# A change to a kernel

A Trainium2 kernel in raw Bass. Each change is traced through the code before it is run; then its result is given, and at the end why.

## The inputs

From the reference program:

~~~python
kernel_name = 'mk_cond_resid_d4_seqx_r4_1d0675'
~~~

The reference program's inputs, by name, type and shape:

~~~text
x: float32 [32, 256, 256]
cond_512: float32 [32, 128]
L0_cond_down_project: float32 [256, 64]
L0_cond_down_gamma: float32 [128, 64]
L0_cond_down_beta: float32 [128, 64]
L0_cond_up_project: float32 [64, 256]
L0_cond_up_gamma: float32 [128, 256]
L0_cond_up_beta: float32 [128, 256]
L1_cond_weight: float32 [256, 256]
L1_cond_bias: float32 [256]
L1_cond_affine_w: float32 [256, 128]
L1_cond_affine_b: float32 [256]
L2_cond_k_aff_w: float32 [256, 128]
L2_cond_k_aff_b: float32 [256]
L2_cond_k_w: float32 [256, 256]
L2_cond_k_b: float32 [256]
L2_cond_o_aff_w: float32 [256, 128]
L2_cond_o_aff_b: float32 [256]
L2_cond_o_w: float32 [256, 256]
L2_cond_o_b: float32 [256]
L3_cond_W_dec: float32 [128, 7710]
L3_cond_b_dec: float32 [7710]
L3_cond_V: float32 [30, 256]
~~~

## The kernel

This version passes the check below. Parts that the changes do not touch are left out, as marked.

~~~python
from contextlib import ExitStack
import numpy as np
import concourse.bass as bass
from concourse import mybir
F32 = mybir.dt.float32
ALU = mybir.AluOpType
ACT = mybir.ActivationFunctionType
AX = mybir.AxisListType
P = 128
C = 2
H, DH = 16, 16
G = 8
NG = 32
NQ = 4
NC = 4
CLAMP = 256.0
EPS = 1e-8
SETUP = 11392
UNROLL = 6
PA_STYLE1, PA_STYLEK, PA_DEMOD1, PA_N = 0, 2, 4, 6
PB_STYLEO, PB_DEMODO, PB_ULAST, PB_U = 0, 2, 4, 5
def build(nc, xT, condT, from_cond, w3T, columns, dproj, uproj, kb, wdec, bdec, bdec_last, vmat, ident, outT):
    B, _, _, S = xT.shape
    D = C * P
    HID = uproj.shape[0]
    K = vmat.shape[0]
    CD = condT.shape[0]
    GAIN = float(np.float32(1.0) / np.sqrt(CD).astype(np.float32))
    SCALE = 1.0 / float(np.sqrt(DH))
    KP = HID // 2 + 2
    PB_N = PB_U + C * KP
    NROW = 2 * HID + 2 * D + D
    R_DG, R_DB, R_UG, R_UB, R_DK = 0, HID, 2 * HID, 2 * HID + D, 2 * HID + 2 * D
    W = C * S
    assert W == 512 and S == 2 * P and D == H * DH
    with ExitStack() as ctx:
        def sb(name, shape, dt=F32):
            return ctx.enter_context(nc.sbuf_tensor(name, shape, dt))
        def psum(name):
            return ctx.enter_context(nc.psum_tensor(name, [P, W], F32))
        def sem(name):
            return ctx.enter_context(nc.semaphore(name))
        rows_dram = nc.dram_tensor("rows_dram", [B, NROW], F32).ap()
# ... lines 44 to 60 left out
        x1, y1, yc = sb("x1", [P, W]), sb("y1", [P, W]), sb("yc", [P, W])
        x2 = sb("x2", [P, UNROLL, W])
        kx = sb("kx", [P, W])
        ct, km = sb("ct", [P, W]), sb("km", [P, 2 * W])
# ... lines 65 to 83 left out
        def setup_columns(at, n):
            return su[:, at:at + n * C * B].rearrange("p (n c b) -> p n c b", n=n, c=C)
# ... lines 86 to 92 left out
        ps_g = ctx.enter_context(nc.psum_tensor("ps_g", [P, 4, W], F32))
        ps_s, ps_a, ps_t, ps_l = (ps_g[:, n, :] for n in range(4))
        ps_p = ps_t
        LOW, LOWP = slice(HID, HID + K), slice(HID, HID + KP)
# ... lines 97 to 120 left out
        def after(eng, s, b, per=1):
            if isinstance(b, int) and b < 0:
                return
            eng.wait_ge(s, (b + 1) * per if per > 1 else b + 1)
        def pair_count(b, par):
            return (b - par) * 8 + 16
        def quarters_count(b, slot):
            return (b - slot) * (8 * NQ) + 16 * NQ
        N_SMALL = 7
# ... lines 130 to 132 left out
        FIRST, LAST = 8, 26
        assert (LAST - FIRST) % UNROLL == 0 and LAST + 5 < B
        def has(b):
            return not isinstance(b, int) or 0 <= b < B
        def steps(eng, step):
            for i in range(-4, FIRST):
                step(i, i % UNROLL)
            with eng.Fori(FIRST, LAST - UNROLL + 1, UNROLL) as i:
                for j in range(UNROLL):
                    step(i + j, (FIRST + j) % UNROLL)
            for i in range(LAST, B + 2):
                step(i, i % UNROLL)
        block = ctx.enter_context(nc.Block())
        @block.sync
# ... lines 147 to 168 left out
            def keys_to_diagonal(b, slot):
                after(sp, ct_ready, b)
                after(sp, s_done, b - 2)
                for q in range(NQ):
                    sp.dma_start(bk[32 * q:32 * q + 32, slot, q, :], ct[32 * q:32 * q + 32, :]).then_inc(bk_in[slot], 16)
            def values_to_rows(b, slot):
                after(sp, vt_ready, b)
                if b >= 2:
                    sp.wait_ge(bv_in[slot], quarters_count(b - 2, slot))
                for a in range(2):
                    for n in range(2):
                        sp.dma_start(vx[n:P:2, slot, a * D:(a + 1) * D], vt[a:P:2, slot, n * D:(n + 1) * D]).then_inc(vx_in[slot], 16)
            def values_to_diagonal(b, slot):
                sp.wait_ge(vx_in[slot], quarters_count(b, slot))
                after(sp, av_done, b - 2)
                for q in range(NQ):
                    sp.dma_start(bv[32 * q:32 * q + 32, slot, q, :], vx[32 * q:32 * q + 32, slot, :]).then_inc(bv_in[slot], 16)
# ... lines 186 to 195 left out
        def _(pe):
# ... lines 197 to 216 left out
            def second_scales():
                pe.wait_ge(su_act, SA_ROWS)
                pe.matmul(ps_g[:, 2, 0:2 * HID], second, gbd, start=True, stop=True)
                pe.matmul(ps_l, second, gbu, start=True, stop=True).then_inc(su_pe, 1)
            def first_key_demodulations():
                pe.wait_ge(su_dve, SU_ROWS)
                for b in range(2):
                    mm = pe.matmul(ps_g[:, 0, b * D:(b + 1) * D], idn[0:B, b:b + 1].to_broadcast([B, P]), rows[:, R_DK:R_DK + D],
                                   start=True, stop=True)
                mm.then_inc(su_pe, 1)
            def variances(out, n, sq):
                for o in range(C):
                    for c in range(C):
                        mm = pe.matmul(out[:, o * B:(o + 1) * B], sq[:, c * D + o * P:c * D + (o + 1) * P], sty2[:, n, c, :],
                                       start=(c == 0), stop=(c == C - 1), skip_group_check=True)
                mm.then_inc(su_pe, 1)
            def decoder(part):
                pe.wait_ge(ld_wdec[part // 2], 16)
                c, k0 = part // 2, (part % 2) * (K // 2)
                after(pe, dec_turned, part - 2)
                of_feature = wds[:, c * P * K:(c + 1) * P * K].rearrange("p (q f k) -> p q k f", q=4, k=K)
                for q in range(4):
                    mm = pe.matmul(ps_g[32 * q:32 * q + 32, 1 + part % 2 * 2, 0:K // 2 * 32], cond[:, :],
                                   of_feature[:, q, k0:k0 + K // 2, :], start=True, stop=True, skip_group_check=True)
                mm.then_inc(dec_done, 1)
            def decoder_last():
                pe.matmul(ps_h[LOW, 0:B], wds[:, D * K:(D + 1) * K], cond[:, :], start=True, stop=True,
                          skip_group_check=True).then_inc(su_pe, 1)
            def last_row(b):
                return min(b, B - 1) if isinstance(b, int) else b
            def down_and_l3_in(b, par, b3, slot):
                if has(b):
# ... lines 249 to 266 left out
            def up_and_l3_out(b, b3):
                if has(b):
                    after(pe, wu_ready, b)
                    after(pe, hid_ready, b)
                    after(pe, x1_ready, b - 1)
                if has(b3):
                    after(pe, rr_ready, b3)
                    after(pe, xo_ready, b3 - 1)
                for c in range(C):
                    if has(b):
                        mm = pe.matmul(ps_f[:, c * S:(c + 1) * S], wu[:, c * P:(c + 1) * P], hid[:, :],
                                       start=True, stop=True, skip_group_check=True)
                        if c == C - 1:
                            mm.then_inc(up_done, 1)
                    if has(b3):
                        mm = pe.matmul(ps_l[:, c * S:(c + 1) * S], vms[LOWP, c * P:(c + 1) * P], rr[LOWP, :],
                                       start=True, stop=True, skip_group_check=True)
                        if c == C - 1:
                            mm.then_inc(l3_done, 1)
            def l1(b):
                after(pe, w1_ready, b)
                after(pe, x1_ready, b)
                after(pe, y1_ready, b - 1)
                for o in range(C):
                    for c in range(C):
                        mm = pe.matmul(ps_1[:, o * S:(o + 1) * S], w1[:, c, o * P:(o + 1) * P],
                                       x1[:, c * S:(c + 1) * S], start=(c == 0), stop=(c == C - 1),
                                       skip_group_check=True)
                mm.then_inc(l1_done, 1)
            def key(b, slot, par):
                after(pe, wk_ready, b)
                after(pe, x2_ready, b)
                after(pe, kx_ready, b - 1)
                after(pe, z_ready, b - 4)
                for a in range(2):
                    for c in range(C):
                        mm = pe.matmul(ps_k[:, a * D:(a + 1) * D], x2[:, slot, c * S + a * P:c * S + (a + 1) * P],
                                       wk[:, par, c, :], start=(c == 0), stop=(c == C - 1), skip_group_check=True)
                mm.then_inc(key_done, 1)
            def scores(b, slot):
                after(pe, km_ready, b)
                pe.wait_ge(bk_in[slot], quarters_count(b, slot))
                after(pe, sd_ready, b - 1)
                out = ps_s.rearrange("p (m q r j) -> p m r q j", q=NQ, r=2, j=H)
                for m in range(NC):
                    for r in range(2):
                        for c in range(NC):
                            g = r * 16 + c * NC + m
                            mm = pe.matmul(out[32 * c:32 * c + 32, m, r], km[:, 2 * H * g:2 * H * (g + 1)],
                                           bk[:, slot, :, H * g:H * g + H], start=True, stop=True, skip_group_check=True)
                mm.then_inc(s_done, 1)
            def turn_probs(b):
                after(pe, pr_ready, b)
                after(pe, ot_ready, b - 1)
                for n in range(W // P):
                    mm = pe.transpose(ps_p[:, n * P:(n + 1) * P], pr[:, n * P:(n + 1) * P], idn[:, :])
                mm.then_inc(p_done, 1)
            def attend(b, slot):
                pe.wait_ge(bv_in[slot], quarters_count(b, slot))
                after(pe, am_ready, b)
                after(pe, on_ready, b - 1)
                for m in range(NC):
                    for a in range(2):
                        for c in range(NC):
                            g = m * 8 + c * 2 + a
                            v = a * 16 + c * NC + m
                            at = (m * 2 + a) * NQ * DH
                            mm = pe.matmul(ps_a[32 * c:32 * c + 32, at:at + NQ * DH], am[:, 2 * H * g:2 * H * (g + 1)],
                                           bv[:, slot, :, DH * v:DH * v + DH], start=True, stop=True, skip_group_check=True)
                mm.then_inc(av_done, 1)
            def turn(b):
                after(pe, on_ready, b)
                after(pe, am_ready, b)
                for c in range(C):
                    tokens = ps_t[:, c * S:(c + 1) * S].rearrange("p (t r m) -> p r m t", t=G, r=2)
                    for r in range(2):
                        mm = pe.transpose(tokens[:, r], on[:, r * D + c * P:r * D + (c + 1) * P], idn[:, :])
                mm.then_inc(t_done, 1)
            def out_proj(b, par):
                after(pe, wo_ready, b)
                after(pe, ot_ready, b)
                after(pe, z_ready, b - 1)
                after(pe, kx_ready, last_row(b + 3))
                for o in range(C):
                    for c in range(C):
                        mm = pe.matmul(ps_o[:, o * S:(o + 1) * S], wo[:, par, c, o * P:(o + 1) * P],
                                       ot[:, c * S:(c + 1) * S], start=(c == 0), stop=(c == C - 1),
                                       skip_group_check=True)
                mm.then_inc(o_done, 1)
            def fill(i, j):
                down_and_l3_in(i + 4, j % 2, i - 2, j % 2)
                if i == -4:
                    variances(ps_k, 0, x2[:, 0, :])
                up_and_l3_out(i + 4, i - 2)
                if has(i + 1):
                    scores(i + 1, (j + 1) % 2)
                if has(i + 3):
                    key(i + 3, (j + 3) % UNROLL, (j + 1) % 2)
                if i == -4:
                    second_scales()
                l1(i + 4)
                if i == -4:
                    first_key_demodulations()
                    pe.wait_ge(bc1_ready, 2)
                    variances(ps_l, 2, x2[:, 1, :])
                if has(i + 1):
                    decoder(0)
                    decoder(1)
                    decoder_last()
                    turn_probs(i + 1)
            def step(i, j):
                if i == B:
                    out_proj(i - 1, (j + 1) % 2)
                if i == 2:
                    pe.wait_ge(su_dve, SU_LAST)
                if has(i + 4) or has(i - 2):
                    down_and_l3_in(i + 4, j % 2, i - 2, j % 2)
                if has(i + 1):
                    scores(i + 1, (j + 1) % 2)
                if i == 0:
                    decoder(2)
                    decoder(3)
                    pe.wait_ge(dec_turned, 3)
                if has(i):
                    attend(i, j % 2)
                if has(i + 4) or has(i - 2):
                    up_and_l3_out(i + 4, i - 2)
                if has(i - 1) and i < B:
                    out_proj(i - 1, (j + 1) % 2)
                if has(i):
                    turn(i)
                if has(i + 4):
                    l1(i + 4)
                if has(i + 3):
                    key(i + 3, (j + 3) % UNROLL, (j + 1) % 2)
                if has(i + 1):
                    turn_probs(i + 1)
            for i in range(-4, 0):
                fill(i, i % UNROLL)
            for i in range(0, B + 2):
                step(i, i % UNROLL)
        @block.scalar
        def _(act):
            act.dma_start(fcs[:, 3 * D:], from_cond[:, 3 * D:]).then_inc(ld_gamma, 16)
            act.wait_ge(ld_w3, 16)
            act.activation(x3[:, 0, :], wks[:, :, :].rearrange("p c d -> p (c d)"), ACT.Square).then_inc(su_act, 1)
            act.activation(x2[:, 0, :], w1s[:, :, :].rearrange("p c d -> p (c d)"), ACT.Square)
            act.activation(x2[:, 1, :], wos[:, :, :].rearrange("p c d -> p (c d)"), ACT.Square).then_inc(su_act, 1)
            act.dma_start(wds[:, 0:P * K], wdec[:, 0:P * K]).then_inc(ld_wdec[0], 16)
            act.wait_ge(su_pe, SP_BC0)
            act.copy(bc[:, 0, 0:2 * HID], ps_f[:, 0:2 * HID])
            act.copy(bc[:, 0, R_UG:R_UG + 2 * D], ps_1[:, :]).then_inc(bc0_ready, 1)
            act.wait_ge(su_dve, SU_VARK)
            act.activation(rk1[:, :], rk0[:, :], ACT.Sqrt).then_inc(su_act, 1)
            act.wait_ge(su_pe, SP_ROWS)
            act.copy(rows[:, 0:2 * HID], ps_g[0:B, 1, 0:2 * HID])
            act.copy(rows[:, R_UG:R_UG + 2 * D], ps_g[0:B, 2, :]).then_inc(su_act, 1)
            def put_styles():
                act.wait_ge(su_dve, SU_STY)
                act.copy(pa_all[:, :, PA_STYLE1:PA_STYLE1 + 2].rearrange("p b c -> p c b"), sty[:, 0, :, :])
                act.copy(pa_all[:, :, PA_STYLEK:PA_STYLEK + 2].rearrange("p b c -> p c b"), sty[:, 1, :, :])
                act.copy(pb_all[:, :, PB_STYLEO:PB_STYLEO + 2].rearrange("p b c -> p c b"), sty[:, 2, :, :]).then_inc(su_act, 1)
                act.wait_ge(su_act, SA_STY)
                act.copy(pa[:, 0:PA_DEMOD1], pa_all[:, 0, 0:PA_DEMOD1]).then_inc(su_act, 1)
            def put_demodulation():
                act.wait_ge(su_dve, SU_DEMOD1)
                act.copy(pa[:, PA_DEMOD1:], pa_all[:, 0, PA_DEMOD1:]).then_inc(pa_ready, 1)
            def root(n, su):
                act.wait_ge(su_dve, su)
                act.activation(dt1[:, n, :, :], dem[:, n, :, :], ACT.Sqrt).then_inc(su_act, 1)
            def load_x(b, par):
                after(act, x1_ready, b - 2)
                act.dma_start(xin[:, par, :], xT[bass.ds(b, 1), :, :, :].rearrange("o p c s -> p (o c s)")).then_inc(x_in[par], 16)
            def load_bc(b, par):
                after(act, wk_ready, b - 2)
                after(act, wd_ready, b - 2)
                after(act, wu_ready, b - 2)
                act.dma_start(bc[:, par, :], rows_dram[bass.ds(b, 1), :].to_broadcast([P, NROW])).then_inc(bc_in[par], 16)
            def store(b, par):
                after(act, xo_ready, b)
                act.dma_start(outT[bass.ds(b, 1), :, :, :].rearrange("o p c s -> p (o c s)"), xo[par]).then_inc(out_st[par], 16)
            def pair_keys(b):
                if isinstance(b, int) and b == 0:
                    act.wait_ge(su_dve, SU_PAIR)
                after(act, ct_ready, b)
                after(act, s_done, b - 1)
                for x in range(2):
                    ins = act.activation(km[:, :].rearrange("p (u x h) -> p x u h", x=2, h=H)[:, x], ct[:, :].rearrange("p (u h) -> p u h", h=H), ACT.Copy, scale=pair[:, x:x + 1])
                ins.then_inc(km_ready, 1)
            def make_w1(b):
                after(act, wk_ready, b - 1)
                after(act, y1_ready, b - 1)
                if isinstance(b, int) and b == 0:
                    act.wait_ge(su_act, SA_PA0)
                else:
                    act.copy(pa[:, :], pa_all[:, bass.ds(b, 1), :].rearrange("p o n -> p (o n)")).then_inc(pa_ready, 1)
                    after(act, pa_ready, b)
                after(act, l1_done, b - 1)
                for c in range(C):
                    ins = act.activation(w1[:, c, :], w1s[:, c, :], ACT.Copy, scale=pa[:, PA_STYLE1 + c:PA_STYLE1 + c + 1])
                ins.then_inc(w1_ready, 1)
            def make_wo(b, par):
                if isinstance(b, int) and b == 0:
                    act.wait_ge(dec_out, 1)
                    act.wait_ge(su_dve, SU_DEMODO)
                after(act, r_done, b - 2)
                after(act, rr_ready, b - 2)
                act.copy(pb[:, par, :], pb_all[:, bass.ds(b, 1), :].rearrange("p o n -> p (o n)")).then_inc(pb_ready, 1)
                after(act, pb_ready, b)
                after(act, o_done, b - 2)
                for c in range(C):
                    ins = act.activation(wo[:, par, c, :], wos[:, c, :], ACT.Copy, scale=pb[:, par, PB_STYLEO + c:PB_STYLEO + c + 1])
                ins.then_inc(wo_ready, 1)
            def relu(b):
                after(act, down_done, b)
                after(act, up_done, b - 1)
                act.activation(hid[:, :], ps_h[0:HID, 0:S], ACT.Relu).then_inc(hid_ready, 1)
            def y(b):
                after(act, l1_done, b)
                after(act, pa_ready, b)
                after(act, yc_ready, b - 1)
                for c in range(C):
                    ins = act.activation(y1[:, c * S:(c + 1) * S], ps_1[:, c * S:(c + 1) * S], ACT.Identity,
                                         scale=pa[:, PA_DEMOD1 + c:PA_DEMOD1 + c + 1], bias=b1s[:, c:c + 1])
                ins.then_inc(y1_ready, 1)
            def take_probs(b):
                after(act, p_done, b)
                after(act, av_done, b - 1)
                for x in range(2):
                    ins = act.activation(am[:, :].rearrange("p (u x h) -> p x u h", x=2, h=H)[:, x], ps_p.rearrange("p (u h) -> p u h", h=H), ACT.Copy, scale=pair[:, x:x + 1])
                ins.then_inc(am_ready, 1)
            def exp(b):
                after(act, sd_ready, b)
                after(act, pr_ready, b - 1)
                after(act, sum_ready, b - 1)
                act.activation(ex, sc, ACT.Exp, scale=SCALE).then_inc(ex_ready, 1)
            def take_turned(b):
                after(act, t_done, b)
                after(act, o_done, b - 1)
                act.copy(ot, ps_t).then_inc(ot_ready, 1)
            def z(b, par):
                after(act, o_done, b)
                after(act, x3_ready, b - 1)
                for c in range(C):
                    ins = act.activation(zz[:, c * S:(c + 1) * S], ps_o[:, c * S:(c + 1) * S], ACT.Identity,
                                         scale=pb[:, par, PB_DEMODO + c:PB_DEMODO + c + 1], bias=obs[:, c:c + 1])
                ins.then_inc(z_ready, 1)
            def r(b, par):
                after(act, r_done, b)
                after(act, l3_done, b - 1)
                act.activation(rr[LOWP, :], ps_h[LOWP, 0:S], ACT.Identity, bias=pb[LOWP, par, PB_ULAST:PB_ULAST + 1]).then_inc(rr_ready, 1)
            def loads(b, par):
                if has(b) and (not isinstance(b, int) or b >= 2):
                    load_x(b, par)
                    if isinstance(b, int) and b == 4:
                        act.wait_ge(rows_out, 32)
                    if not isinstance(b, int) or b >= 4:
                        load_bc(b, par)
            def fill(i, j):
                relu(i + 4)
                if i == -4:
                    put_styles()
                make_w1(i + 4)
                if i == -4:
                    root(0, SU_VAR1)
                    act.wait_ge(su_pe, SP_BC1)
                    act.copy(bc[:, 1, 0:2 * HID], ps_g[:, 2, 0:2 * HID]).then_inc(bc1_ready, 1)
                    act.copy(bc[:, 1, R_UG:R_UG + 2 * D], ps_l).then_inc(bc1_ready, 1)
                    put_demodulation()
                if has(i + 1):
                    exp(i + 1)
                    pair_keys(i + 2)
                y(i + 4)
                if i == -3:
                    pair_keys(0)
                if i == -4:
                    act.dma_start(wds[:, P * K:], wdec[:, P * K:]).then_inc(ld_wdec[1], 16)
                    root(1, SU_VARO)
                loads(i + 6, j % 2)
            def step(i, j):
                if isinstance(i, int) and i < 0:
                    fill(i, j)
                    return
                if has(i):
                    take_probs(i)
                if isinstance(i, int) and i == B:
                    z(i - 1, (j + 1) % 2)
                if has(i + 4):
                    relu(i + 4)
                if has(i - 2):
                    r(i - 2, j % 2)
                if isinstance(i, int) and i == 1:
                    make_wo(0, 0)
                if has(i) and not (isinstance(i, int) and i == 0):
                    make_wo(i, j % 2)
                if has(i + 4):
                    make_w1(i + 4)
                if has(i + 1):
                    exp(i + 1)
                if has(i + 2):
                    pair_keys(i + 2)
                if has(i - 1) and not (isinstance(i, int) and i == B):
                    z(i - 1, (j + 1) % 2)
                if has(i):
                    take_turned(i)
                loads(i + 6, j % 2)
                if has(i + 4):
                    y(i + 4)
                if has(i - 2):
                    store(i - 2, j % 2)
            steps(act, step)
            for par in range(2):
                act.wait_ge(out_st[par], 16 * B // 2)
        @block.gpsimd
        def _(pool):
            pool.memset(vms[:, :], 0.0).then_inc(zero_m, 1)
            pool.memset(pb_all[:, :, PB_ULAST:PB_N], 0.0).then_inc(zero_m, 1)
            pool.memset(bk[:, :, :, :], 0.0).then_inc(zero_k, 1)
            def make_x2(b, slot):
                after(pool, yc_ready, b)
                after(pool, x1_ready, b)
                after(pool, x3_ready, b - UNROLL)
                after(pool, key_done, b - UNROLL)
                pool.tensor_tensor(x2[:, slot, :], x1[:, :], yc[:, :], ALU.add).then_inc(x2_ready, 1)
            def probs(b):
                after(pool, inv_ready, b)
                after(pool, ex_ready, b)
                after(pool, p_done, b - 1)
                pool.tensor_tensor(pr.rearrange("p (v j r) -> p v r j", r=2, j=H), ex.rearrange("p (v r j) -> p v r j", r=2, j=H),
                                   sinv[:, :].rearrange("p (v r) -> p v r", r=2).unsqueeze(3).to_broadcast([P, NG // 2, 2, H]),
                                   ALU.mult).then_inc(pr_ready, 1)
            def make_x3(b, slot, par):
                after(pool, z_ready, b)
                after(pool, x2_ready, b)
                after(pool, xo_ready, b - 2)
                pool.tensor_tensor(x3[:, par, :], x2[:, slot, :], zz, ALU.add).then_inc(x3_ready, 1)
            def make_wk(b, par):
                after(pool, pa_ready, b)
                after(pool, wk_ready, b - 1)
                after(pool, key_done, b - 2)
                pool.wait_ge(bc_in[par], pair_count(b - 2, par))
                pool.tensor_tensor(wk[:, par, :, :], wks[:, :, :], bc[:, par, R_DK:R_DK + D].unsqueeze(1).to_broadcast([P, C, D]),
                                   ALU.mult).then_inc(wk_half, 1)
                after(pool, wk_half, b - 4)
                pool.tensor_tensor(wk[:, par, :, :], wk[:, par, :, :], pa[:, PA_STYLEK:PA_STYLEK + C].unsqueeze(2).to_broadcast([P, C, D]),
                                   ALU.mult).then_inc(wk_ready, 1)
            both = [P, C, HID]
            def scale_down(b, par):
                if isinstance(b, int) and b == 1:
                    pool.wait_ge(bc1_ready, 1)
                elif not isinstance(b, int) or b > 1:
                    pool.wait_ge(bc_in[par], pair_count(b - 2, par))
                row = bc[:, par, :]
                after(pool, down_done, b - 1)
                pool.tensor_tensor(wd[:, :, :], dpj[:, :, :], row[:, R_DG:R_DG + HID].unsqueeze(1).to_broadcast(both),
                                   ALU.mult).then_inc(wd_half, 1)
                after(pool, wd_half, b)
                pool.tensor_tensor(wd[:, :, :], wd[:, :, :], row[:, R_DB:R_DB + HID].unsqueeze(1).to_broadcast(both),
                                   ALU.add).then_inc(wd_ready, 1)
            def scale_up(b, par):
                row = bc[:, par, :]
                if isinstance(b, int) and b == 1:
                    pool.wait_ge(bc1_ready, 2)
                after(pool, up_done, b - 1)
                pool.tensor_tensor(wu[:, :], upj[:, :], row[0:HID, R_UG:R_UG + D], ALU.mult).then_inc(wu_half, 1)
                after(pool, wu_half, b)
                pool.tensor_tensor(wu[:, :], wu[:, :], row[0:HID, R_UB:R_UB + D], ALU.add).then_inc(wu_ready, 1)
            def fill(i, j):
                scale_down(i + 5, (j + 1) % 2)
                scale_up(i + 5, (j + 1) % 2)
                if has(i + 1):
                    probs(i + 1)
                make_x2(i + 4, (j + 4) % UNROLL)
            def step(i, j):
                if isinstance(i, int) and i < 0:
                    fill(i, j)
                    return
                if has(i + 5):
                    scale_down(i + 5, (j + 1) % 2)
                if has(i + 4):
                    make_wk(i + 4, j % 2)
                if has(i + 5):
                    scale_up(i + 5, (j + 1) % 2)
                if has(i + 1):
                    probs(i + 1)
                if has(i - 1):
                    make_x3(i - 1, (j - 1) % UNROLL, (j + 1) % 2)
                if has(i + 4):
                    make_x2(i + 4, (j + 4) % UNROLL)
            pool.wait_ge(ld_small, 16 * N_SMALL)
            pool.wait_ge(bc0_ready, 1)
            scale_down(0, 0)
            scale_up(0, 0)
            pool.memset(bv[:, :, :, :], 0.0).then_inc(zero_v, 1)
            steps(pool, step)
        @block.vector
        def _(dve):
            count = [0]
            def setup(ins):
                count[0] += 1
                ins.then_inc(su_dve, 1)
                dve.wait_ge(su_dve, count[0])
            dve.wait_ge(su_pe, SP_STY)
            dve.wait_ge(ld_cond, 16 * 3)
            styles = ps_h[:, 0:3 * C * B].rearrange("p (n c b) -> p n c b", n=3, c=C)
            for n in range(3):
                for c in range(C):
                    ins = dve.tensor_scalar(sty[:, n, c, :], styles[:, n, c, :], GAIN if n == 0 else 1.0,
                                            afb[:, n, c:c + 1], ALU.mult, ALU.add)
            setup(ins)
            assert count[0] == SU_STY
            setup(dve.tensor_tensor(sty2[:, :, :, :].rearrange("p n c b -> p (n c b)"), sty[:, :, :, :].rearrange("p n c b -> p (n c b)"),
                                    sty[:, :, :, :].rearrange("p n c b -> p (n c b)"), ALU.mult))
            assert count[0] == SU_STY2
            def newton(var, root, tmp, out):
                yield dve.reciprocal(tmp, root)
                yield dve.tensor_tensor(root, tmp, tmp, ALU.mult)
                yield dve.scalar_tensor_tensor(out=root, in0=root, scalar=-0.5, in1=var, op0=ALU.mult, op1=ALU.mult)
                yield dve.scalar_tensor_tensor(out=out, in0=root, scalar=1.5, in1=tmp, op0=ALU.add, op1=ALU.mult)
            dve.wait_ge(su_pe, SP_VARK)
            setup(dve.tensor_scalar(rk0[:, :], ps_g[0:B, 0, 0:D], EPS, None, ALU.add))
            assert count[0] == SU_VARK
            dve.wait_ge(su_act, SA_ROOTK)
            for ins in newton(rk0[:, :], rk1[:, :], kx[0:B, 0:D], rows[:, R_DK:R_DK + D]):
                setup(ins)
            assert count[0] == SU_ROWS
            def variances(n, ps, made):
                dve.wait_ge(su_pe, made)
                setup(dve.tensor_scalar(dem[:, n, :, :].rearrange("p c b -> p (c b)"), ps[:, 0:C * B], EPS, None, ALU.add))
            def demodulation(n, root, dst):
                dve.wait_ge(su_act, root)
                var, first, tmp = (t[:, n, :, :].rearrange("p c b -> p (c b)") for t in (dem, dt1, dt2))
                for ins in newton(var, first, tmp, var):
                    setup(ins)
                setup(dve.tensor_copy(dst.rearrange("p b c -> p c b"), dem[:, n, :, :]))
            def first_demodulation():
                variances(0, ps_k, SP_VAR1)
                assert count[0] == SU_VAR1
                demodulation(0, SA_ROOT1, pa_all[:, :, PA_DEMOD1:PA_DEMOD1 + 2])
                assert count[0] == SU_DEMOD1
            def output_demodulation():
                variances(1, ps_l, SP_VARO)
                assert count[0] == SU_VARO
                demodulation(1, SA_ROOTO, pb_all[:, :, PB_DEMODO:PB_DEMODO + 2])
                assert count[0] == SU_DEMODO
            def rows_of_pairs():
                dve.wait_ge(ld_small, 16 * N_SMALL)
                setup(dve.tensor_reduce(pair[:, :], idn[:, :].rearrange("p (m x) -> p x m", x=2), AX.X, ALU.max))
                assert count[0] == SU_PAIR
            def decoder_last():
                dve.wait_ge(zero_m, 2)
                dve.wait_ge(ld_small, 16 * N_SMALL)
                dve.wait_ge(su_pe, SP_LAST)
                setup(dve.tensor_scalar(pb_all[LOW, :, PB_ULAST], ps_h[LOW, 0:B], bdl[LOW, 0:1], None, ALU.add))
                assert count[0] == SU_LAST
            def turn_decoder(part):
                dve.wait_ge(zero_m, 2)
                dve.wait_ge(dec_done, part + 1)
                at = PB_U + part // 2 * KP + part % 2 * (K // 2)
                dve.transpose(pb_all[:, :, at:at + K // 2].rearrange("p b k -> p k b"),
                              ps_g[:, 1 + part % 2 * 2, 0:K // 2 * 32]).then_inc(dec_turned, 1)
            def decoder_bias():
                dve.wait_ge(dec_turned, 4)
                dst = pb_all[:, :, PB_U:PB_N].rearrange("p b (c k) -> p b c k", c=C)[:, :, :, 0:K]
                dve.tensor_tensor(dst, dst, bds[:, :, :].unsqueeze(1).to_broadcast([P, B, C, K]), ALU.add).then_inc(dec_out, 1)
            def make_wk(b, par):
                after(dve, pa_ready, b)
                after(dve, key_done, b - 2)
                if b < 2:
                    dve.wait_ge(su_pe, SP_DK)
                    demod = ps_g[:, 0, b * D:(b + 1) * D]
                else:
                    dve.wait_ge(bc_in[par], pair_count(b - 2, par))
                    demod = bc[:, par, R_DK:R_DK + D]
                for c in range(C):
                    ins = dve.scalar_tensor_tensor(out=wk[:, par, c, :], in0=wks[:, c, :], scalar=pa[:, PA_STYLEK + c:PA_STYLEK + c + 1],
                                                   in1=demod, op0=ALU.mult, op1=ALU.mult)
                ins.then_inc(wk_ready, 1)
            def make_x1(b, par):
                after(dve, up_done, b)
                after(dve, l1_done, b - 1)
                after(dve, x2_ready, b - 1)
                dve.scalar_tensor_tensor(out=x1[:, :], in0=xin[:, par, :], scalar=2.0, in1=ps_f[:, :],
                                         op0=ALU.mult, op1=ALU.add).then_inc(x1_ready, 1)
            def clip(b):
                after(dve, y1_ready, b)
                after(dve, x2_ready, b - 1)
                dve.tensor_scalar(yc[:, :], y1[:, :], -CLAMP, CLAMP, ALU.max, ALU.min).then_inc(yc_ready, 1)
            def take_keys(b):
                after(dve, key_done, b)
                after(dve, ct_ready, b - 1)
                after(dve, vt_ready, b - 1)
                dve.tensor_tensor(kx[:, :].rearrange("p (a f) -> p a f", a=2), ps_k[:, :].rearrange("p (a f) -> p a f", a=2),
                                  kbr[:, :].unsqueeze(1).to_broadcast([P, 2, D]), ALU.add).then_inc(kx_ready, 1)
            def turn_keys(b, slot):
                after(dve, kx_ready, b)
                after(dve, km_ready, b - 1)
                if not isinstance(b, int) or b >= 1:
                    dve.wait_ge(bk_in[1 - slot], quarters_count(b - 1, 1 - slot))
                dve.transpose(ct[:, :].rearrange("p (u h) -> p h u", h=H),
                              kx[:, :].rearrange("p (a h d) -> p h d a", a=2, h=H)).then_inc(ct_ready, 1)
            def turn_values(b, slot):
                after(dve, kx_ready, b)
                if not isinstance(b, int) or b >= 2:
                    dve.wait_ge(vx_in[slot], quarters_count(b - 2, slot))
                dve.transpose(vt[:, slot, :].rearrange("p (u d) -> p d u", d=DH),
                              kx[:, :].rearrange("p (a j d) -> p d j a", a=2, j=H)).then_inc(vt_ready, 1)
            def softmax_max(b):
                after(dve, s_done, b)
                dve.tensor_reduce(smax[:, :], ps_s.rearrange("p (u j) -> p u j", j=H), AX.X, ALU.max).then_inc(max_ready, 1)
            def softmax_shift(b):
                after(dve, max_ready, b)
                after(dve, ex_ready, b - 1)
                dve.tensor_tensor(sc.rearrange("p (u j) -> p u j", j=H), ps_s.rearrange("p (u j) -> p u j", j=H),
                                  smax[:, :].unsqueeze(2).to_broadcast([P, NG, H]), ALU.subtract).then_inc(sd_ready, 1)
            def softmax_sum(b):
                after(dve, ex_ready, b)
                dve.tensor_reduce(ssum[:, :], ex.rearrange("p (u j) -> p u j", j=H), AX.X, ALU.add).then_inc(sum_ready, 1)
            def softmax_inverse(b):
                after(dve, sum_ready, b)
                after(dve, pr_ready, b - 1)
                dve.reciprocal(sinv[:, :], ssum[:, :]).then_inc(inv_ready, 1)
            def turn_attended(b):
                after(dve, av_done, b)
                after(dve, t_done, b - 1)
                dve.transpose(on.rearrange("p (r h d) -> p d r h", r=2, h=H),
                              ps_a.rearrange("p (m d) -> p d m", d=DH)).then_inc(on_ready, 1)
            def make_out(b, par):
                after(dve, l3_done, b)
                after(dve, x3_ready, b)
                if not isinstance(b, int) or b >= 2:
                    dve.wait_ge(out_st[par], (b - par) * 8)
                dve.tensor_tensor(xo[par], x3[:, par, :], ps_l, ALU.add).then_inc(xo_ready, 1)
            def fill(i, j):
                make_x1(i + 4, j % 2)
                if i == -4:
                    first_demodulation()
                make_wk(i + 4, j % 2)
                if i == -2 or i == -3:
                    take_keys(i + 3)
                    turn_keys(i + 3, (j + 1) % 2)
                    turn_values(i + 3, (j + 1) % 2)
                if has(i + 1):
                    softmax_max(i + 1)
                    softmax_shift(i + 1)
                    take_keys(i + 3)
                    turn_keys(i + 3, (j + 1) % 2)
                    softmax_sum(i + 1)
                    softmax_inverse(i + 1)
                clip(i + 4)
                if i == -4:
                    output_demodulation()
                    rows_of_pairs()
                if has(i + 1):
                    turn_values(i + 3, (j + 1) % 2)
                    turn_decoder(0)
                    turn_decoder(1)
                    decoder_last()
            def step(i, j):
                if isinstance(i, int) and i < 0:
                    fill(i, j)
                    return
                keys = has(i + 2) and not (isinstance(i, int) and i == 0)
                if keys:
                    take_keys(i + 2)
                    turn_keys(i + 2, j % 2)
                if has(i + 1):
                    softmax_max(i + 1)
                    softmax_shift(i + 1)
                if isinstance(i, int) and i == 0:
                    turn_decoder(2)
                if has(i):
                    turn_attended(i)
                if has(i + 4):
                    make_x1(i + 4, j % 2)
                if has(i + 1):
                    softmax_sum(i + 1)
                    softmax_inverse(i + 1)
                if keys:
                    turn_values(i + 2, j % 2)
                if has(i - 2):
                    make_out(i - 2, j % 2)
                if has(i + 4):
                    clip(i + 4)
                if isinstance(i, int) and i == 0:
                    turn_decoder(3)
                    decoder_bias()
            steps(dve, step)
def kernel(x, cond_512, L0_cond_down_project, L0_cond_down_gamma, L0_cond_down_beta, L0_cond_up_project,
           L0_cond_up_gamma, L0_cond_up_beta, L1_cond_weight, L1_cond_bias, L1_cond_affine_w, L1_cond_affine_b,
           L2_cond_k_aff_w, L2_cond_k_aff_b, L2_cond_k_w, L2_cond_k_b, L2_cond_o_aff_w, L2_cond_o_aff_b,
           L2_cond_o_w, L2_cond_o_b, L3_cond_W_dec, L3_cond_b_dec, L3_cond_V):
    import numpy as _np
    import concourse.bacc as _bacc
    from concourse import mybir as _mybir
    from concourse.bass_utils import run_bass_kernel_spmd as _run
    B, S, D = x.shape
    K = L3_cond_V.shape[0]
    def chunks(w):
        w = _np.asarray(w)
        return w.reshape(D // 128, 128, -1).transpose(1, 0, 2)
    def column(v):
        return _np.asarray(v).reshape(D // 128, 128).T
    arrays = {
        "xT": _np.asarray(x).transpose(0, 2, 1).reshape(B, D // 128, 128, S).transpose(0, 2, 1, 3),
        "condT": _np.asarray(cond_512).T,
        "from_cond": _np.concatenate([_np.asarray(L1_cond_affine_w).T, _np.asarray(L2_cond_k_aff_w).T,
                                      _np.asarray(L2_cond_o_aff_w).T, _np.asarray(L0_cond_down_gamma),
                                      _np.asarray(L0_cond_down_beta), _np.asarray(L0_cond_up_gamma),
                                      _np.asarray(L0_cond_up_beta)], 1),
        "w3T": _np.stack([chunks(_np.asarray(w).T) for w in (L1_cond_weight, L2_cond_k_w, L2_cond_o_w)], 1),
        "columns": _np.stack([column(v) for v in (L1_cond_affine_b, L2_cond_k_aff_b, L2_cond_o_aff_b,
                                                  L1_cond_bias, L2_cond_o_b)], 1),
        "dproj": chunks(L0_cond_down_project),
        "uproj": _np.asarray(L0_cond_up_project),
        "kb": _np.asarray(L2_cond_k_b).reshape(1, D),
        "wdec": _np.asarray(L3_cond_W_dec),
        "bdec": chunks(_np.asarray(L3_cond_b_dec)[:D * K].reshape(D, K)),
        "bdec_last": _np.asarray(L3_cond_b_dec)[D * K:].reshape(K, 1),
        "vmat": _np.asarray(L3_cond_V),
        "ident": _np.eye(128, dtype=_np.float32),
    }
    arrays = {n: _np.ascontiguousarray(a) for n, a in arrays.items()}
    nc = _bacc.Bacc("TRN2", target_bir_lowering=False, num_devices=1)
    args = [nc.dram_tensor(n, a.shape, _mybir.dt.from_np(a.dtype), kind="ExternalInput").ap() for n, a in arrays.items()]
    args.append(nc.dram_tensor("outT", arrays["xT"].shape, _mybir.dt.float32, kind="ExternalOutput").ap())
    build(nc, *args)
    r = _run(nc, [arrays], core_ids=[0])
    out = _np.asarray(r.results[0]["outT"])
    return out.transpose(0, 2, 1, 3).reshape(B, D, S).transpose(0, 2, 1)
~~~

## The check

Each version is built for the chip and then run in the instruction-level simulator with its race detector on. The run must end, and the outputs must be finite and agree with the reference within bounds. A version can fail by a data race, a semaphore race, a deadlock, NaN or inf, wrong values, a read of memory that it has not written, or a refusal by the build. The simulator fills memory that was never written with NaN and refuses most reads of bytes that still belong to an earlier tile.

## Change 1, to the kernel above

~~~diff
--- before.py
+++ after.py
@@ -387,18 +387,18 @@
                     decoder(2)
                     decoder(3)
                     pe.wait_ge(dec_turned, 3)
+                if has(i - 1) and i < B:
+                    out_proj(i - 1, (j + 1) % 2)
                 if has(i):
                     attend(i, j % 2)
                 if has(i + 4) or has(i - 2):
                     up_and_l3_out(i + 4, i - 2)
-                if has(i - 1) and i < B:
-                    out_proj(i - 1, (j + 1) % 2)
+                if has(i + 3):
+                    key(i + 3, (j + 3) % UNROLL, (j + 1) % 2)
                 if has(i):
                     turn(i)
                 if has(i + 4):
                     l1(i + 4)
-                if has(i + 3):
-                    key(i + 3, (j + 3) % UNROLL, (j + 1) % 2)
                 if has(i + 1):
                     turn_probs(i + 1)
             for i in range(-4, 0):
@@ -453,13 +453,15 @@
                 for x in range(2):
                     ins = act.activation(km[:, :].rearrange("p (u x h) -> p x u h", x=2, h=H)[:, x], ct[:, :].rearrange("p (u h) -> p u h", h=H), ACT.Copy, scale=pair[:, x:x + 1])
                 ins.then_inc(km_ready, 1)
-            def make_w1(b):
+            def put_parameters(b):
                 after(act, wk_ready, b - 1)
                 after(act, y1_ready, b - 1)
                 if isinstance(b, int) and b == 0:
                     act.wait_ge(su_act, SA_PA0)
                 else:
                     act.copy(pa[:, :], pa_all[:, bass.ds(b, 1), :].rearrange("p o n -> p (o n)")).then_inc(pa_ready, 1)
+            def make_w1(b):
+                if not isinstance(b, int) or b > 0:
                     after(act, pa_ready, b)
                 after(act, l1_done, b - 1)
                 for c in range(C):
@@ -526,6 +528,7 @@
                 relu(i + 4)
                 if i == -4:
                     put_styles()
+                put_parameters(i + 4)
                 make_w1(i + 4)
                 if i == -4:
                     root(0, SU_VAR1)
@@ -547,33 +550,35 @@
                 if isinstance(i, int) and i < 0:
                     fill(i, j)
                     return
+                if isinstance(i, int) and i == B:
+                    z(i - 1, (j + 1) % 2)
+                if has(i + 4):
+                    put_parameters(i + 4)
                 if has(i):
                     take_probs(i)
-                if isinstance(i, int) and i == B:
-                    z(i - 1, (j + 1) % 2)
                 if has(i + 4):
                     relu(i + 4)
                 if has(i - 2):
                     r(i - 2, j % 2)
+                if has(i + 1):
+                    exp(i + 1)
+                if has(i - 1) and not (isinstance(i, int) and i == B):
+                    z(i - 1, (j + 1) % 2)
+                if has(i + 4):
+                    make_w1(i + 4)
+                if has(i + 2):
+                    pair_keys(i + 2)
                 if isinstance(i, int) and i == 1:
                     make_wo(0, 0)
                 if has(i) and not (isinstance(i, int) and i == 0):
                     make_wo(i, j % 2)
-                if has(i + 4):
-                    make_w1(i + 4)
-                if has(i + 1):
-                    exp(i + 1)
-                if has(i + 2):
-                    pair_keys(i + 2)
-                if has(i - 1) and not (isinstance(i, int) and i == B):
-                    z(i - 1, (j + 1) % 2)
                 if has(i):
                     take_turned(i)
+                if has(i - 2):
+                    store(i - 2, j % 2)
                 loads(i + 6, j % 2)
                 if has(i + 4):
                     y(i + 4)
-                if has(i - 2):
-                    store(i - 2, j % 2)
             steps(act, step)
             for par in range(2):
                 act.wait_ge(out_st[par], 16 * B // 2)
@@ -641,18 +646,18 @@
                 if isinstance(i, int) and i < 0:
                     fill(i, j)
                     return
+                if has(i + 4):
+                    make_wk(i + 4, j % 2)
+                if has(i + 3) and not (isinstance(i, int) and i == 0):
+                    make_x2(i + 3, (j + 3) % UNROLL)
                 if has(i + 5):
                     scale_down(i + 5, (j + 1) % 2)
-                if has(i + 4):
-                    make_wk(i + 4, j % 2)
+                if has(i - 1):
+                    make_x3(i - 1, (j - 1) % UNROLL, (j + 1) % 2)
+                if has(i + 1):
+                    probs(i + 1)
                 if has(i + 5):
                     scale_up(i + 5, (j + 1) % 2)
-                if has(i + 1):
-                    probs(i + 1)
-                if has(i - 1):
-                    make_x3(i - 1, (j - 1) % UNROLL, (j + 1) % 2)
-                if has(i + 4):
-                    make_x2(i + 4, (j + 4) % UNROLL)
             pool.wait_ge(ld_small, 16 * N_SMALL)
             pool.wait_ge(bc0_ready, 1)
             scale_down(0, 0)
@@ -826,28 +831,26 @@
                 if isinstance(i, int) and i < 0:
                     fill(i, j)
                     return
-                keys = has(i + 2) and not (isinstance(i, int) and i == 0)
-                if keys:
-                    take_keys(i + 2)
-                    turn_keys(i + 2, j % 2)
+                if has(i + 3) and not (isinstance(i, int) and i == 0):
+                    clip(i + 3)
                 if has(i + 1):
                     softmax_max(i + 1)
                     softmax_shift(i + 1)
                 if isinstance(i, int) and i == 0:
                     turn_decoder(2)
+                if has(i + 1):
+                    softmax_sum(i + 1)
+                    softmax_inverse(i + 1)
                 if has(i):
                     turn_attended(i)
                 if has(i + 4):
                     make_x1(i + 4, j % 2)
-                if has(i + 1):
-                    softmax_sum(i + 1)
-                    softmax_inverse(i + 1)
-                if keys:
-                    turn_values(i + 2, j % 2)
                 if has(i - 2):
                     make_out(i - 2, j % 2)
-                if has(i + 4):
-                    clip(i + 4)
+                if has(i + 3):
+                    take_keys(i + 3)
+                    turn_keys(i + 3, (j + 1) % 2)
+                    turn_values(i + 3, (j + 1) % 2)
                 if isinstance(i, int) and i == 0:
                     turn_decoder(3)
                     decoder_bias()
~~~

### Trace

1. Diff, hunk by hunk.
   - PE step: `out_proj(i-1)` moves ahead of `attend(i)`, and `key(i+3)` moves ahead of `turn(i)` and `l1(i+4)`. This touches ps_o, ps_k, o_done and key_done.
   - ACT helpers: the copy into `pa` becomes `put_parameters(b)`; `make_w1` keeps the pa_ready and l1_done waits.
   - ACT fill: `put_parameters` is called before `make_w1`.
   - ACT step: new order is the final z, put_parameters(i+4), take_probs(i), relu(i+4), r(i-2), exp(i+1), z(i-1), make_w1(i+4), pair_keys(i+2), make_wo, take_turned(i), store(i-2), loads, y(i+4).
   - Pool step: make_wk(i+4), make_x2(i+3), scale_down(i+5), make_x3(i-1), probs(i+1), scale_up(i+5).
   - DVE step: clip(i+3) first, softmax sum and inverse before turn_attended, and keys and values of row i+3 at the end in place of i+2 at the start.

2. Coverage of rows by the shifted calls. `fill(-1)` does `clip(3)` on DVE and `make_x2(3)` on Pool. Step 0 skips both through `not (isinstance(i, int) and i == 0)`, and step 1 does row 4. The last is i = B-4 with row B-1. Fill takes keys 0 (i=-3), 1 (i=-2) and 2 (i=-1); step 0 now takes row 3 with slot (0+1)%2 = 1. In the loop, FIRST=8 gives j=2, so row 11 uses slot 3%2 = 1. Every row appears once, with the right parity.

3. `pa` overwritten earlier? `put_parameters(4)` in step 0 waits `wk_ready` for row 3 and `y1_ready` for row 3. Row 3's readers are make_wk (covered by wk_ready), and make_w1(3) and y(3), which precede on ACT with y1_ready attached to the later one. The ACT reader `make_w1(4)` still has `after(act, pa_ready, b)`. For b=0, the copy comes from `put_styles`, guarded by `act.wait_ge(su_act, SA_PA0)`. The single buffer is protected.

4. Does the later clip lose a guard on yc or y1? `y(i+4)` waits `yc_ready` for i+3, which DVE issues first in step i; `clip(i+3)` waits y1_ready(i+3), from ACT step i-1, and x2_ready(i+2), from Pool step i-1. `make_x1(i+4)` waits x2_ready(i+3), which Pool issues after make_wk(i+4). That needs pa_ready(i+4), now first on ACT, and key_done(i+2), from PE step i-1. No cycle arises through these.

5. Keys one row earlier. `turn_keys(i+3)` waits km_ready(i+2), from ACT step i, and bk_in of row i+2. For row 3, slot 1: `quarters_count(2, 0)` = 2*32+64 = 128, met by four DMAs of 16 for each of rows 0 and 2. Those need ct_ready(2) and s_done(0), both from fill. The overwrite of ct thus follows both readers. `kx` waits ct_ready and vt_ready of the previous row. The order of SP's calls is left out, and no verdict is taken from it.

6. ps_k and ps_o: `out_proj(b)` waits `kx_ready` for b+3; in step i that is row i+2, now taken in DVE step i-1. `key(i+3)` waits `z_ready` for i-1, and z(i-1) is in ACT step i. So PE must pass out_proj(i-1), then ACT must reach z(i-1) before PE can issue key(i+3). In a middle step i=10: out_proj(9) needs wo_ready(9) from `make_wo(9)` in ACT step 9, and ot_ready(9) from `take_turned(9)` in ACT step 9. z(9) then needs only o_done(9). Before z(9), ACT needs p_done(10), down_done(14) (PE producer in left-out lines), r_done(8) and sd_ready(11), the last from scores(11), which is ahead of out_proj(9). The steady state is consistent.

7. First trips: where does row 0's `wo` come from? Step 0 excludes it by `if has(i) and not (isinstance(i, int) and i == 0)`. Fill has no make_wo. The only producer is `if isinstance(i, int) and i == 1: make_wo(0, 0)`. Is that still ahead of everything that depends on it?
   - ACT step 1 now runs put_parameters(5), take_probs(1), relu(5), exp(2), z(0, 0), make_w1(5), pair_keys(3), make_wo(0,0), make_wo(1,1).
   - `z(0)` is selected: `has(i - 1)` is has(0), and i is 1, not B.
   - z begins with `after(act, o_done, b)`, i.e. wait o_done >= 1.
   - The only increment of o_done is `mm.then_inc(o_done, 1)` in out_proj. The first call is PE step 1's `out_proj(0, 0)`, since step 0 fails has(-1).
   - out_proj(0) begins with `after(pe, wo_ready, b)`, i.e. wo_ready >= 1.
   - wo_ready is incremented only in make_wo, first by make_wo(0,0), which sits behind z(0) on the same ACT instruction stream.
   
   The loop is ACT z(0) → PE out_proj(0) → ACT make_wo(0). The two ACT items belong to one in-order stream, and a sequencer blocked at the wait for z(0) never issues the later ones. The Trainium skill's PSUM page describes the ScalarE queue as strict FIFO. Before the change make_wo(0,0) preceded z(0), so this cycle is new.

8. Can another path break it? In step 1, take_probs(1), relu(5) or exp(2) might stop ACT earlier, but that is a stall as well. No other engine increments wo_ready or o_done in the printed lines; the visible waits on o_done are in ACT's make_wo, take_turned and z. Left-out SP and PE lines are unlikely producers: `then_inc` in out_proj and make_wo already gives exactly one per row. PE stops at out_proj(0), ahead of attend(1). DVE then stops at turn_attended(1), for want of av_done >= 2, and Pool at make_x3(0), for want of z_ready.

9. Could a race be reported in step 0 first? `turn_decoder(2)` reads bank 1 of ps_g and `decoder(3)` writes bank 3. PE waits `dec_turned, 3` before attend(0). `decoder(2)` and `decoder(3)` wait dec_turned 1 and 2. ps_l is next written by up_and_l3_out(., 0) in step 2, beyond the stall. key(3) waits wk_ready, x2_ready and kx_ready(2). make_wk(4) on slot 0 waits key_done(2) and bc_in. Aliases of sc, ex, on and zz lie in left-out lines; the sum before turn_attended only delays the write of `on`. Nothing printed gives an unordered pair by then.

10. Weighing: the row rotation, the pa split and the key shift hold where visible. The wait cycle at i=1 depends on no timing and occurs on every schedule. The forecast is that ACT, PE, DVE and Pool stop in step 1 and the run never ends.

Verdict before the run: it deadlocks (chance of passing: 2 in 100).

### Result

The version deadlocked.

~~~text
DeadlockException: Deadlock detected!
simulate(): machine quiescent with 7 timeline(s) still parked — deadlock:
  Core 0: PE waits for ACT, ACT waits for PE.
  The program has branches, so an instruction said to be still to come may never run.
  Core 0: PE is stuck at I-979 (EventSemaphore, just before kernel.py:352): wo_ready (Sem133) is 0 and must be >= 1. ACT I-4840 (Activation, kernel.py:480) would add 1, but comes 11 instructions after I-4825, where ACT is stuck; 19 more instructions would add to it.
  Core 0: ACT is stuck at I-4825 (Activation, kernel.py:513): o_done (Sem166) is 0 and must be >= 1. PE I-983 (Matmult, kernel.py:352) would add 1, but comes 4 instructions after I-979, where PE is stuck; 31 more instructions would add to it.
  Core 0: PL is stuck at I-5981 (EventSemaphore, just before kernel.py:607): z_ready (Sem167) is 0 and must be >= 1. ACT I-4826 (Activation, kernel.py:513) would add 1, but comes 1 instruction after I-4825, where ACT is stuck; 19 more instructions would add to it.
  Core 0: DVE is stuck at I-6665 (EventSemaphore, just before kernel.py:797): av_done (Sem162) is 1 and must be >= 2. PE I-1018 (Matmult, kernel.py:334) would add 1, but comes 37 instructions after I-979, where PE is stuck; 30 more instructions would add to it.
  Core 0: SP is stuck at I-140 (EventSemaphore, just before kernel.py:173): ct_ready (Sem150) is 4 and must be >= 5. DVE I-6678 (StreamTranspose, kernel.py:771) would add 1, but comes 7 instructions after I-6665, where DVE is stuck; 15 more instructions would add to it.
~~~

## Trying a fix

Step 7 found this fault: PE I-979 lacks wo_ready (0, needs 1), and ACT I-4825 lacks o_done (0, needs 1). The repair must put `make_wo(0, 0)` ahead of row 0's `z`; its former place after `r` does so, with the other moves kept.

~~~diff
--- before.py
+++ after.py
@@ -561,4 +561,6 @@
                 if has(i - 2):
                     r(i - 2, j % 2)
+                if isinstance(i, int) and i == 1:
+                    make_wo(0, 0)
                 if has(i + 1):
                     exp(i + 1)
@@ -569,6 +571,4 @@
                 if has(i + 2):
                     pair_keys(i + 2)
-                if isinstance(i, int) and i == 1:
-                    make_wo(0, 0)
                 if has(i) and not (isinstance(i, int) and i == 0):
                     make_wo(i, j % 2)
~~~

wo_ready for row 0 no longer stands behind `z(0)`. `make_wo(0, 0)` waits for dec_out from DVE step 0, which DVE had already left when it stuck in step 1, so no new cycle appears. Later rows get `wo` one step before their `z`. What remains is a race through aliases or through SP's order in left-out lines, which the stall may have hidden; the printed waits cover the shifted rows. Chance of passing: 82 in 100.

The patched version passed the check.

The run confirms that moving `make_wo(0, 0)` ahead of `z` lets the program end, and it reports no race; the patched version was not run on a chip. The patch cures the fault. It gives up only the later place of that one call, so `exp(2)` now also stands behind the wait for `dec_out`. By the printed waits, placing the call at the top of step 1 would break the cycle too (not run). The hunks kept were not tested singly.

## Why change 1 failed

A wait may not stand ahead, on one in-order engine, of the instruction whose result another engine needs before it can satisfy that wait. The rule follows from the code's waits and in-order issue, which the trace took from the skill page. Before the change, `make_wo(0, 0)` preceded `z` in step 1. From row 1 on, `make_wo(i)` runs one step before its `z`, so only row 0 was exposed. A chip would hang too, since the cycle does not depend on timing (not run).

The trace in hindsight. The forecast was right, and step 7 decided it. One detail of step 6 is false: it says "z(9) then needs only o_done(9)", but `z` also opens with `after(act, x3_ready, b - 1)`, so it needs x3_ready(8), from `make_x3(8)` in Pool step 9; that wait plays no part in this deadlock. Step 6 also leaves out that sd_ready(11) comes from `softmax_shift(11)` on DVE, which waits for `scores(11)`. Step 1 is wrong on one place: before the change, `turn_values` of row i+2 stood after `softmax_inverse`, not at the start of the DVE step. The message bears out step 2's move of row 3's keys into step 0, with ct_ready at 4. Step 8's predicted stops for DVE and Pool match; it did not list SP, which also parks. Step 6 leaned on `down_and_l3_in`, partly left out, and step 9 left the aliases of `sc`, `ex`, `on` and `zz` open. The patched version keeps the key shift and the `pa` split and passes, so the simulator finds no fault in them; that settles nothing about the chip.

To carry over. When a software-pipelined step is reordered on an in-order engine, trace the first trips by hand, above all a producer called only at a special index such as `i == 1`: it must stay ahead of any wait on the same engine that its result, through another engine, has to satisfy.
